# A change to a kernel

A Trainium2 kernel in raw Bass. Each change is traced through the code before it is run; then its result is given, and at the end why.

## The inputs

From the reference program:

~~~python
kernel_name = 'mk_perceiver_d4_seqx_r4_5959c8'
~~~

The reference program's inputs, by name, type and shape:

~~~text
x: float32 [16, 64, 256]
ctx_1024: float32 [16, 1601, 256]
mask_BxSxS2_bk0: bool [16, 64, 1601]
L0_xattn_w_q: float32 [256, 256]
L0_xattn_w_k: float32 [256, 256]
L0_xattn_w_v: float32 [256, 256]
L0_xattn_w_o: float32 [256, 256]
L0_attn_Wq: float32 [4, 256, 256]
L0_attn_bq: float32 [4, 256]
L0_attn_Wk: float32 [4, 256, 256]
L0_attn_bk: float32 [4, 256]
L0_attn_Wv: float32 [4, 256, 256]
L0_attn_bv: float32 [4, 256]
L0_attn_Wo: float32 [4, 256, 256]
L0_attn_bo: float32 [4, 256]
L0_attn_W1: float32 [4, 256, 1024]
L0_attn_b1: float32 [4, 1024]
L0_attn_W2: float32 [4, 1024, 256]
L0_attn_b2: float32 [4, 256]
L0_attn_ln1_s: float32 [4, 256]
L0_attn_ln1_b: float32 [4, 256]
L0_attn_ln2_s: float32 [4, 256]
L0_attn_ln2_b: float32 [4, 256]
L0_attn_lnf_s: float32 [256]
L0_attn_lnf_b: float32 [256]
L0_ffn_gate_w: float32 [8, 256]
L0_ffn_W1: float32 [8, 256, 256]
L0_ffn_b1: float32 [8, 256]
L0_ffn_W2: float32 [8, 256, 256]
L0_ffn_b2: float32 [8, 256]
L1_xattn_Wq: float32 [256, 256]
L1_xattn_Wk: float32 [256, 256]
L1_xattn_Wv: float32 [256, 256]
L1_xattn_gru_wih: float32 [768, 256]
L1_xattn_gru_whh: float32 [768, 256]
L1_xattn_gru_bih: float32 [768]
L1_xattn_gru_bhh: float32 [768]
L1_xattn_slot_norm_w: float32 [256]
L1_xattn_input_norm_w: float32 [256]
L1_attn_w_qkv: float32 [768, 256]
L1_attn_b_qkv: float32 [768]
L1_attn_w_o: float32 [256, 256]
L1_attn_b_o: float32 [256]
L1_ffn_integration_weight: float32 [256]
L1_ffn_mu: float32 [256]
L1_ffn_router_w1: float32 [256, 64]
L1_ffn_router_b1: float32 [64]
L1_ffn_router_w2: float32 [64, 8]
L1_ffn_router_b2: float32 [8]
L1_ffn_halt_w1: float32 [256, 64]
L1_ffn_halt_b1: float32 [64]
L1_ffn_halt_w2: float32 [64, 1]
L1_ffn_halt_b2: float32 [1]
L1_ffn_expert_w1: float32 [8, 512, 64]
L1_ffn_expert_b1: float32 [8, 64]
L1_ffn_expert_w2: float32 [8, 64, 768]
L1_ffn_expert_b2: float32 [8, 768]
L1_ffn_shared_w1: float32 [512, 64]
L1_ffn_shared_b1: float32 [64]
L1_ffn_shared_w2: float32 [64, 768]
L1_ffn_shared_b2: float32 [768]
L1_ffn_shared_weight: float32 []
L1_ffn_refine_w1: float32 [256, 512]
L1_ffn_refine_b1: float32 [512]
L1_ffn_refine_w2: float32 [512, 256]
L1_ffn_refine_b2: float32 [256]
L2_xattn_Wq: float32 [256, 256]
L2_xattn_Wkv: float32 [512, 256]
L2_xattn_Wo: float32 [256, 256]
L2_xattn_nbias: float32 [1]
L2_attn_Wq: float32 [256, 256]
L2_attn_bq: float32 [256]
L2_attn_Wk: float32 [256, 256]
L2_attn_bk: float32 [256]
L2_attn_Wv: float32 [256, 256]
L2_attn_bv: float32 [256]
L2_attn_Wo: float32 [256, 256]
L2_attn_bo: float32 [256]
L2_attn_projection: float32 [16, 64, 16]
L2_ffn_gate_w: float32 [16, 256]
L2_ffn_expert_bias: float32 [16]
L2_ffn_w_gate: float32 [16, 256, 256]
L2_ffn_w_up: float32 [16, 256, 256]
L2_ffn_w_down: float32 [16, 256, 256]
L2_ffn_shared_gate_w: float32 [256, 256]
L2_ffn_shared_up_w: float32 [256, 256]
L2_ffn_shared_down_w: float32 [256, 256]
L3_xattn_Wq: float32 [256, 256]
L3_xattn_bq: float32 [256]
L3_xattn_Wk: float32 [256, 256]
L3_xattn_bk: float32 [256]
L3_xattn_Wv: float32 [256, 256]
L3_xattn_bv: float32 [256]
L3_attn_W_attn: float32 [768, 256]
L3_attn_b_attn: float32 [768]
L3_attn_W_proj: float32 [256, 256]
L3_attn_b_proj: float32 [256]
L3_attn_rel_emb: float32 [32, 16]
L3_ffn_weight_q: int8 [256, 256]
L3_ffn_weight_scale: float32 [256]
L3_ffn_bias: float32 [256]
~~~

## The kernel

This version passes the check below. Parts that the changes do not touch are left out, as marked.

~~~python
from contextlib import ExitStack, contextmanager
import numpy as np
import concourse.bass as bass
from concourse import mybir
F32 = mybir.dt.float32
BF16 = mybir.dt.bfloat16
U8 = mybir.dt.uint8
I8 = mybir.dt.int8
I32 = mybir.dt.int32
U32 = mybir.dt.uint32
ACT = mybir.ActivationFunctionType
ALU = mybir.AluOpType
AX = mybir.AxisListType.X
P = 128
B = 16
S = 64
D = 256
KT = D // P
T = B * S // P
N = B * S
NH = 512
H = 16
DH = D // H
HPT = P // DH
PAIRS = H // 2
SK = 1601
CT = -(-SK // P)
LAST = SK - (CT - 1) * P
BANKFULS = [(c, min(NH, SK - c)) for c in range(0, SK, NH)]
CHUNK = -(-SK // len(BANKFULS))
CHUNKS = [(c, min(CHUNK, SK - c)) for c in range(0, SK, CHUNK)]
@contextmanager
def signals(nc, stage, names):
    held = [nc.alloc_semaphore(f"{stage}_{n}") for n in names.split()]
    yield held
    nc.clear_and_free_semaphores(held)
    nc.all_engine_barrier()
class Steps:
    def __init__(self, eng, sem):
        self.eng, self.sem, self.n = eng, sem, 0
    def done(self, ins):
        self.n += 1
        ins.then_inc(self.sem, 1)
    def wait(self):
        self.eng.wait_ge(self.sem, self.n)
class Env:
    pass
def keys_of(k):
    return P if k < CT - 1 else LAST
def load_all(sp, loads, sem):
    for dst, src in loads:
# ... lines 52 to 54 left out
def wview(ap):
    return ap.rearrange("(k p) n -> p k n", p=P)
def layernorm(nc, env, stage, src, nat, dst_T, affine=None, early=(), loads=()):
# ... lines 58 to 61 left out
            def _(sp):
                load_all(sp, early, affine_in)
                load_all(sp, loads, loaded)
# ... lines 65 to 114 left out
def turn_rows(nc, env, stage, nat, dst_T, loads=()):
# ... lines 116 to 118 left out
            def _(sp):
                load_all(sp, loads, loaded)
# ... lines 121 to 130 left out
            def _(dve):
                for half in range(2):
                    dve.wait_ge(turned, 2 * half + 2)
                    nc.vector.tensor_copy(dst_T[:, 1, half * NH:(half + 1) * NH],
                                          env.ps[:, 2 * half + 1, :]).then_inc(dve_out, 1)
            @block.scalar
            def _(act):
                for half in range(2):
                    act.wait_ge(turned, 2 * half + 1)
                    nc.scalar.copy(dst_T[:, 0, half * NH:(half + 1) * NH],
                                   env.ps[:, 2 * half, :]).then_inc(act_out, 1)
# ... lines 142 to 145 left out
            def _(pe):
                for t in range(T):
                    for f in range(KT):
                        last = nc.tensor.transpose(env.ps[:, t, f * P:(f + 1) * P],
                                                   src_T[:, f, t * P:(t + 1) * P], env.ident)
                    last.then_inc(turned, 1)
            @block.vector
            def _(dve):
                for t in range(T):
                    dve.wait_ge(turned, t + 1)
                    nc.vector.tensor_tensor(dst[:, t, :], dst[:, t, :], env.ps[:, t, 0:D],
                                            ALU.add).then_inc(added, 1)
def linear_T(nc, env, stage, parts, loads=()):
    groups = []
    for in_T, w, out_T, bias, func in parts:
# ... lines 161 to 173 left out
            def _(sp):
                load_all(sp, loads, loaded)
# ... lines 176 to 217 left out
def linear_rows(nc, env, stage, in_T, parts, loads=()):
# ... lines 219 to 222 left out
            def _(sp):
                load_all(sp, loads, loaded)
# ... lines 225 to 243 left out
def project_add(nc, env, stage, act_T, w, bias, dst, loads=(), also=None, scale=None):
# ... lines 245 to 249 left out
            def _(sp):
                load_all(sp, loads, loaded)
            @block.tensor
            def _(pe):
                for t in range(T):
                    for k in range(kts):
                        last = nc.tensor.matmul(env.ps[:, t, 0:D], act_T[:, k, t * P:(t + 1) * P],
                                                w[:, k, :], start=(k == 0), stop=(k == kts - 1))
                    last.then_inc(product, 1)
# ... lines 259 to 282 left out
    n_in, half = len(w_in), T // 2
# ... lines 284 to 339 left out
def context_heads(nc, env, stage, ctx, ctx_T, q_T, att_T, w_k, w_v, softmax, notmask=None,
                  nb=None):
    with ExitStack() as mem:
        def sb(name, shape, dt=F32):
            return mem.enter_context(nc.sbuf_tensor(f"{stage}_{name}", shape, dt))
        k_T = sb("k_T", [P, KT, SK])
        v = sb("v", [P, CT, D])
        q_bd = sb("q_bd", [P, KT, HPT, S])
        sc = sb("sc", [P, CT, H, S])
# ... lines 349 to 353 left out
        num, den = sb("num", [P, KT, S]), sb("den", [P, KT, S])
# ... lines 355 to 361 left out
            mask_in4 = sb("mask_in4", [P, CT, S // 4], I32)
            mask_u8 = mask_in4[:, :, :].bitcast(U8)
            cap = sb("cap", [P, CT, S])
        ps = env.ps
# ... lines 366 to 374 left out
        def take_keys(copy, g, bank):
            m, (at, n) = g // len(CHUNKS), CHUNKS[g % len(CHUNKS)]
            return copy(k_T[:, m, at:at + n], ps[:, bank, 0:n])
# ... lines 378 to 383 left out
        def take_values(copy, t):
            return copy(v[0:keys_of(t), t, :], ps[0:keys_of(t), t % 4, 0:D])
# ... lines 386 to 404 left out
        KG = KT * len(CHUNKS)
# ... lines 406 to 410 left out
                def _(sp):
                    if not softmax:
                        load_mask(sp, 0, mask_in)
                @block.gpsimd
                def _(pool):
                    for half in range(KT):
                        spread_queries(half, 0).then_inc(q_ready, 1)
                    if not softmax:
                        pool.wait_ge(mask_in, 32)
                        set_cap(pool, cap_ready)
# ... lines 421 to 441 left out
                def _(dve):
                    for t in range(1, CT, 2):
                        dve.wait_ge(v_product, t + 1)
                        take_values(nc.vector.tensor_copy, t).then_inc(v_dve, 1)
# ... lines 446 to 467 left out
                    def _(sp):
                        if not softmax:
                            load_mask(sp, (b + 1) % B, mask_in)
                        sp.dma_start(ctx_T[:, :, :], ctx[(b + 1) % B].rearrange(
                            "(k p) n -> p k n", p=P)).then_inc(next_ctx, 16)
                        sp.wait_ge(next_ctx, 16)
# ... lines 474 to 705 left out
def scoped(nc, name):
    mem = ExitStack()
    def sb(n, shape, dt=F32):
        return mem.enter_context(nc.sbuf_tensor(f"{name}_{n}", shape, dt))
    return mem, sb
def l0_xattn(nc, env, d):
    mem, sb = scoped(nc, "x0")
    with mem:
        wq, wk, wv, wo = (sb(n, [P, KT, D]) for n in ("wq", "wk", "wv", "wo"))
        q_T, att_T = sb("q_T", [P, KT, N]), sb("att_T", [P, KT, N])
        ctx_T = sb("ctx_T", [P, KT, SK])
# ... lines 717 to 723 left out
def l0_attn(nc, env, d):
    mem, sb = scoped(nc, "e0")
    FF = 4 * D
    FT = FF // P
    HALF = T // 2
    with mem:
        y = sb("y", [P, T, D])
        wq, wk, wv, wo = (sb(n, [P, KT, D]) for n in ("wq", "wk", "wv", "wo"))
# ... lines 732 to 736 left out
        q_T, qe_T, att_T = sb("q_T", [P, KT, N]), sb("qe_T", [P, KT, N]), sb("att_T", [P, KT, N])
# ... lines 738 to 767 left out
                def _(dve):
                    for t in range(T):
                        nc.vector.scalar_tensor_tensor(
                            out=y[:, t, :], in0=env.h[:, t, :], scalar=float(D) ** 0.5,
                            in1=pos[:, :], op0=ALU.mult, op1=ALU.add).then_inc(y_set, 1)
                @block.gpsimd
                def _(pool):
                    nc.gpsimd.memset(v_own[:, :, :, :, :], 0.0).then_inc(zeroed, 1)
                    pool.wait_ge(zeroed, 1)
                    for b in range(2):
                        nc.gpsimd.memset(v_own[b * S:(b + 1) * S, :, :, b, P:P + 1], 1.0
                                         ).then_inc(zeroed, 1)
# ... lines 780 to 796 left out
        at = {w[0:3]: g for g, w in enumerate(work)}
        def taken_by(engine, kind, i, j=0):
            return sum(w[3] == engine for w in work[:at[kind, i, j] + 1])
        def bank(kind, i, j=0):
# ... lines 801 to 1024 left out
                                nc.vector.tensor_scalar(den_T[:, :], bank("den", c, f), 1e-6,
                                                        None, ALU.add).then_inc(dve_out, 1)
# ... lines 1027 to 1102 left out
def l0_ffn(nc, env, d):
    E = 8
    CAP = int(1.25 * N / E)
    mem, sb = scoped(nc, "f0")
# ... lines 1107 to 1151 left out
                def _(act):
                    act.wait_ge(shifted, 1)
                    nc.scalar.activation(probs[:, :, :], probs[:, :, :], ACT.Exp).then_inc(exped, 1)
# ... lines 1155 to 1195 left out
def l1_xattn(nc, env, d):
    G3 = 3 * KT
    PAD = CT * P
    mem, sb = scoped(nc, "s1")
    with mem:
        wq, wk, wv = (sb(n, [P, KT, D]) for n in ("wq", "wk", "wv"))
# ... lines 1202 to 1206 left out
        ctx_T = [sb(f"ctx_T{r}", [P, 2, KT, PAD]) for r in range(2)]
# ... lines 1208 to 1214 left out
        att = sb("att", [P, 2, CT, S])
        top, tot = sb("top", [P, 2, CT]), sb("tot", [P, 2, CT])
        rden = sb("rden", [P, 1])
# ... lines 1218 to 1220 left out
        ps = env.ps
# ... lines 1222 to 1234 left out
                             d["ctx_T"][row].rearrange("(k p) n -> p k n", p=P)).then_inc(sem, 16)
# ... lines 1236 to 1284 left out
                def _(sp):
                    sp.wait_ge(cleared, 4)
                    for row in range(2):
                        sp.dma_start(ctx_n[0][0:LAST, row, CT - 1, 0:D],
                                     d["ctx"][row, (CT - 1) * P:SK, :]).then_inc(loaded, 16)
                    sp.wait_ge(loaded, 2 * 16)
# ... lines 1291 to 1300 left out
                def _(act):
                    for t in range(CT):
                        square_act(0, t).then_inc(squared_act, 1)
                        act.wait_ge(squared_act, t + 1)
                @block.vector
                def _(dve):
                    for t in range(CT):
                        square_dve(0, t).then_inc(squared_dve, 1)
                        dve.wait_ge(squared_dve, t + 1)
# ... lines 1310 to 1313 left out
                    def _(sp):
                        load_context(sp, 1 - r, next_pair, next_in)
                    @block.scalar
                    def _(act):
                        nc.scalar.activation(rms[:, :, :], ssq[:, :, :], ACT.Sqrt, scale=1.0 / D,
                                             bias=env.eps6[:, 0:1]).then_inc(rms_ready, 1)
# ... lines 1320 to 1551 left out
def self_attention(nc, env, stage, w, b_col, b_row, att_T, scale, bias, per_head, sb):
    q_T, k_T, v_nat = sb("q_T", [P, KT, N]), sb("k_T", [P, KT, N]), sb("v_nat", [P, T, D])
    q_own, v_own = sb("q_own", [P, KT, 2 * P]), sb("v_own", [P, 2, D])
    k_bd = sb("k_bd", [P, 2, KT, HPT, P])
    sc, p_T = sb("sc", [P, 2, H, P]), sb("p_T", [P, 2, H, P])
    top, tot = sb("top", [P, 2, H]), sb("tot", [P, 2, H])
    halves = sb("halves", [P, KT, P])
    ps = env.ps
# ... lines 1560 to 1575 left out
            def _(dve):
                for ins in place(nc.vector, 0):
                    ins.then_inc(placed, 1)
    with nc.Fori(0, T // 2) as i:
        with signals(nc, f"{stage}_at", "own taken placed s_done top_ready exped normed p_turned "
# ... lines 1581 to 1583 left out
            with nc.Block() as block:
                @block.gpsimd
                def _(pool):
                    pool.wait_ge(s_done, 8)
                    for ins in place(nc.gpsimd, (i + 1) % (T // 2)):
                        ins.then_inc(placed, 1)
# ... lines 1590 to 1633 left out
                def _(dve):
                    steps = Steps(dve, own)
                    for j in range(2):
                        for g in range(4):
                            hs = slice(4 * g, 4 * g + 4)
                            dve.wait_ge(s_done, 4 * j + g + 1)
# ... lines 1640 to 1652 left out
                    for j in range(2):
                        for g in range(4):
                            hs = slice(4 * g, 4 * g + 4)
                            dve.wait_ge(exped, H * j + 4 * g + 4)
# ... lines 1657 to 1679 left out
def l1_attn(nc, env, d):
    mem, sb = scoped(nc, "a1")
    with mem:
        w, wo = sb("w", [P, KT, 3 * D]), sb("wo", [P, KT, D])
        b_col, b_row = sb("b_col", [P, 2 * KT]), sb("b_row", [P, 2, D])
        att_T = sb("att_T", [P, KT, N])
# ... lines 1686 to 1693 left out
def l1_ffn(nc, env, d):
    E, HD, ITERS, G = 8, 64, 2, 4
    STEP = 4
    mem, sb = scoped(nc, "g1")
    with mem:
# ... lines 1699 to 1727 left out
        ps = env.ps
# ... lines 1729 to 1764 left out
        with signals(nc, "g1_route", "own logits shifted exped neg state picked turned turned_out "
# ... lines 1766 to 1768 left out
            with nc.Block() as block:
                @block.sync
                def _(sp):
                    load_all(sp, later, loaded)
                @block.gpsimd
                def _(pool):
                    nc.gpsimd.memset(vel[:, :, :], 0.0).then_inc(state, 1)
                    nc.gpsimd.memset(cv_T[:, KT:2 * KT, :], 0.0).then_inc(state, 1)
                    nc.gpsimd.tensor_copy(cur[:, :, :], env.h[:, :, :]).then_inc(state, 1)
                    nc.gpsimd.tensor_copy(cv_T[:, 0:KT, :], env.h_T[:, :, :]).then_inc(state, 1)
# ... lines 1779 to 1806 left out
                def _(act):
# ... lines 1808 to 1811 left out
                    for n in range(0, 4 * G, 2):
                        act.wait_ge(spread, n + 1)
                        nc.scalar.copy(mask_part(n), ps[:, n % 8, :]).then_inc(act_out, 1)
# ... lines 1815 to 1851 left out
        with nc.Fori(0, ITERS):
# ... lines 1853 to 1858 left out
                    def _(pe):
                        for t in range(T):
                            last = nc.tensor.matmul(ps[:, 0, t:t + 1], r_T[:, 0, t * P:(t + 1) * P],
                                                    hw2[:, 0, :], start=True, stop=True)
                        last.then_inc(product, 1)
                    @block.scalar
                    def _(act):
                        act.wait_ge(own, 1)
                        nc.scalar.activation(halt[:, :], halt[:, :], ACT.Tanh, scale=0.5
                                             ).then_inc(exped, 1)
# ... lines 1869 to 1877 left out
            with nc.Fori(0, T // STEP) as i:
                with signals(nc, "g1_step", "own taken masked ctrl emptied logged used "
# ... lines 1880 to 1882 left out
                    with nc.Block() as block:
                        @block.gpsimd
                        def _(pool):
                            nc.gpsimd.tensor_copy(sh_own[:, :], sh_T[:, 0, group]
                                                  ).then_inc(taken, 1)
                            for j in range(STEP):
# ... lines 1889 to 1891 left out
                                for k in range(2):
                                    nc.gpsimd.tensor_tensor(hm[:, j % 2, k, :, :],
                                                            hid_T[:, :, tile],
                                                            masks[:, k, :, tile],
                                                            ALU.mult).then_inc(masked, 1)
# ... lines 1897 to 1901 left out
                        def _(pe):
                            for j in range(STEP):
                                cols = slice(j * P, (j + 1) * P)
                                for s in range(3):
# ... lines 1906 to 1910 left out
                                    if s:
                                        pe.wait_ge(masked, 2 * j + s)
# ... lines 1913 to 1929 left out
                        def _(act):
                            for j in range(STEP):
# ... lines 1932 to 1934 left out
                                for s in range(3):
# ... lines 1936 to 1939 left out
                                    nc.scalar.activation(th[:, r, s, :, :], pair, ACT.Tanh,
                                                         scale=0.5)
# ... lines 1942 to 1945 left out
                                nc.scalar.activation(lg[:, r, :, :], lg[:, r, :, :], ACT.Exp,
                                                     scale=-1.0).then_inc(logged, 1)
# ... lines 1948 to 2001 left out
                                    nc.vector.scalar_tensor_tensor(
                                        out=state.squeeze(1), in0=acc[:, n, :],
                                        scalar=halt[:, tile], in1=state.squeeze(1),
                                        op0=ALU.mult, op1=ALU.add).then_inc(new_state, 1)
                                dve.wait_ge(new_state, 2 * j + 2)
            turn_rows(nc, env, "g1_cur", cur, cv_T[:, 0:KT])
# ... lines 2008 to 2035 stand in the diff
    with mem:
        wq, wk, wv, wo = (sb(n, [P, KT, D]) for n in ("wq", "wk", "wv", "wo"))
        b_rows = sb("b_rows", [P, 4, D])
        proj = sb("proj", [P, KT, HPT, F])
        qk, v_aug = sb("qk", [P, 2, T, D]), sb("v_aug", [P, T, PAIRS, 2 * DH + 1])
        sq, ssq = sb("sq", [P, 2, T, D]), sb("ssq", [P, 2, T * H])
        q_T, k_T = sb("q_T", [P, KT, N]), sb("k_T", [P, KT, N])
        qf_T, kf = sb("qf_T", [P, PAIRS, N]), sb("kf", [P, T, H * F])
        kv = sb("kv", [P, 2, 2, PAIRS, 2 * DH + 2])
        nrm, att_T = sb("nrm", [P, T, H]), sb("att_T", [P, KT, N])
        ps = env.ps
# ... lines 2047 to 2058 left out
        with signals(nc, "a2_norm", "own sum std normed placed") as (
                own, summed, std_ready, normed, placed):
            with nc.Block() as block:
                @block.gpsimd
                def _(pool):
# ... lines 2064 to 2068 left out
                    nc.gpsimd.memset(v_aug[:, :, :, 2 * DH:2 * DH + 1], 1.0).then_inc(placed, 1)
                @block.scalar
                def _(act):
                    for n in range(2):
                        act.wait_ge(summed, n + 1)
                        nc.scalar.activation(ssq[:, n, :], ssq[:, n, :], ACT.Sqrt,
                                             bias=env.zero[:, 0:1]).then_inc(std_ready, 1)
# ... lines 2076 to 2121 left out
                def _(dve):
                    for g in range(0, len(groups), 2):
                        dve.wait_ge(product, g + 1)
                        nc.vector.tensor_scalar(target(*groups[g]), ps[:, g % 8, :], 0.0, 0.1,
                                                ALU.max, ALU.add).then_inc(dve_out, 1)
# ... lines 2127 to 2136 left out
        with signals(nc, "a2_lin", "own kv_done placed2 o_done o_taken") as (
                own, kv_done, kv_placed, o_done, o_taken):
            with nc.Block() as block:
                @block.tensor
                def _(pe):
                    def key_values(t):
                        if t >= 2:
                            pe.wait_ge(kv_placed, 4 * (t - 1))
                        for b in range(2):
                            rows = slice(b * S, (b + 1) * S)
# ... lines 2147 to 2169 left out
                def _(dve):
# ... lines 2171 to 2187 left out
                    def divide(t):
# ... lines 2189 to 2197 left out
                        nc.vector.tensor_tensor(
# ... lines 2199 to 2201 left out
                            .broadcast_to([P, PAIRS, 2, DH]), ALU.mult).then_inc(o_taken, 1)
# ... lines 2203 to 2209 left out
def l2_ffn(nc, env, d):
    E, TOP, ROUTE_SCALE = 16, 8, 2.826
    mem, sb = scoped(nc, "f2")
    with mem:
        gate, bias = sb("gate", [P, KT, E]), sb("bias", [P, E])
        wg, wu, wd = (sb(n, [P, KT, D]) for n in ("wg", "wu", "wd"))
        scores, sel = sb("scores", [P, T, E]), sb("sel", [P, T, E])
# ... lines 2217 to 2219 left out
        ps = env.ps
# ... lines 2221 to 2238 left out
                def _(act):
                    act.wait_ge(logits, 1)
                    nc.scalar.activation(scores[:, :, :].rearrange("p t e -> p (t e)"),
                                         ps[:, 0, 0:T * E], ACT.Sigmoid).then_inc(exped, 1)
# ... lines 2243 to 2279 left out
def l3_xattn(nc, env, d):
    SCALE = float(D / H) ** 0.5
    mem, sb = scoped(nc, "x3")
    with mem:
        wq, wk, wv = (sb(n, [P, KT, D]) for n in ("wq", "wk", "wv"))
        bq, bk, bv = sb("bq", [P, KT]), sb("bk", [P, KT]), sb("bv", [P, D])
        q_T, q2_T, att_T = (sb(n, [P, KT, N]) for n in ("q_T", "q2_T", "att_T"))
# ... lines 2287 to 2289 left out
        sc, p_T = sb("sc", [P, SK]), sb("p_T", [P, CT, P])
        small, u_n = sb("small", [P, 4]), sb("u_n", [P, D])
        ps = env.ps
# ... lines 2293 to 2303 left out
        def attend(r, pair):
            ctx_T, ctx_n = ctx_Ts[r], ctx_ns[r]
            with signals(nc, f"x3_at{r}", "next_in own q_in s_done shift_ready exped "
# ... lines 2307 to 2309 left out
                with nc.Block() as block:
                    @block.sync
                    def _(sp):
                        row = (2 * pair + 2) % B
                        load_all(sp, [(ctx_Ts[1 - r][:, b, :, :], wview(d["ctx_T"][row + b]))
                                      for b in range(2)] + row_loads(1 - r, row), next_in)
                    @block.tensor
                    def _(pe):
# ... lines 2318 to 2329 left out
                        last.then_inc(s_done, 1)
# ... lines 2331 to 2354 left out
                    def _(act):
                        cols = bass.ds(pair * P, P)
                        nc.scalar.copy(q_own[:, :, :], q2_T[:, :, cols]).then_inc(q_in, 1)
                        nc.scalar.copy(q0_own[:, :, :], q_T[:, :, cols]).then_inc(q_in, 1)
# ... lines 2359 to 2370 left out
                    def _(dve):
                        steps = Steps(dve, own)
                        dve.wait_ge(s_done, 1)
# ... lines 2374 to 2402 left out
def l3_attn(nc, env, d):
    NB = 32
    mem, sb = scoped(nc, "a3")
    with mem:
        w, wo = sb("w", [P, KT, 3 * D]), sb("wo", [P, KT, D])
        b_col, b_row = sb("b_col", [P, 2 * KT]), sb("b_row", [P, 2, D])
        att_T, bias = sb("att_T", [P, KT, N]), sb("bias", [P, H, P])
        onehot, rel_bd = sb("onehot", [P, S // 4, P]), sb("rel_bd", [P, 4, H])
        causal = sb("causal", [P, P])
        ps = env.ps
# ... lines 2413 to 2418 left out
        with signals(nc, "a3_bias", "zeroed table product placed own") as (
                zeroed, table, product, placed, own):
            with nc.Block() as block:
                @block.gpsimd
                def _(pool):
                    nc.gpsimd.memset(rel_bd[:, :, :], 0.0).then_inc(zeroed, 1)
                @block.sync
                def _(sp):
                    sp.wait_ge(zeroed, 1)
                    for r in range(4):
                        sp.dma_start(rel_bd[r * NB:(r + 1) * NB, r, :],
                                     d["L3_attn_rel_emb"]).then_inc(table, 16)
# ... lines 2431 to 2439 left out
                def _(dve):
                    steps = Steps(dve, own)
                    dve.wait_ge(product, 1)
                    for half in range(2):
                        for b in range(2):
                            at = b * S + 32 * half
# ... lines 2446 to 2454 left out
def l3_ffn(nc, env, d):
    MAGIC = 1.5 * 2.0 ** 23
    mem, sb = scoped(nc, "q3")
    with mem:
        w8, w16 = sb("w8", [P, KT, D // 4], I32), sb("w16", [P, KT, D], BF16)
        wscale, bias = sb("wscale", [P, D]), sb("bias", [P, D])
        amax, scale = sb("amax", [P, T]), sb("scale", [P, T])
# ... lines 2462 to 2464 left out
        ps = env.ps
# ... lines 2466 to 2469 left out
        with signals(nc, "q3", "own cast quantised turned x_out product out_ready") as (
                own, cast, quantised, turned, x_out, product, out_ready):
            with nc.Block() as block:
                @block.scalar
                def _(act):
                    nc.scalar.copy(w16[:, :, :], w8[:, :, :].bitcast(I8)).then_inc(cast, 1)
                    nc.scalar.copy(ident16[:, :], env.ident).then_inc(cast, 1)
# ... lines 2477 to 2542 left out
def constants():
    p = np.arange(P)[:, None]
    c = np.arange(P)[None, :]
    ident = (p == c)
    parts = {
        "ident": ident,
        "ones": np.ones((P, P)),
# ... lines 2550 to 2555 stand in the diff
        "iota8": np.tile(np.arange(8), (P, 1)),
        "valid_last": np.repeat(p < LAST, P, 1),
        "cross": np.where(p // S == c // S, 0.0, -1e30),
        "which_head": (p // S == c[:, 0:2]),
        "tenth": np.full((P, 1), 0.1),
# ... lines 2561 to 2563 left out
    at, where, arrays = 0, {}, []
    for name, a in parts.items():
        arrays.append(np.asarray(a, np.float32))
        where[name] = (at, at + a.shape[1])
        at += a.shape[1]
    return np.ascontiguousarray(np.concatenate(arrays, 1)), where
def build(nc, d, out, where, names):
    with ExitStack() as mem:
        def sb(name, shape, dt=F32):
            return mem.enter_context(nc.sbuf_tensor(name, shape, dt))
        env = Env()
        env.x = sb("x", [P, T, D])
        env.h = sb("h", [P, T, D])
        env.h_T = sb("h_T", [P, KT, N])
        env.rows = sb("rows", [P, T, D])
        env.bn, env.mv = sb("bn", [P, T, 6]), sb("mv", [P, T, 2])
        env.std, env.rstd = sb("std", [P, T]), sb("rstd", [P, T])
        consts = sb("consts", [P, d["consts"].shape[1]])
        env.ident = consts[:, where["ident"][0]:where["ident"][1]]
# ... lines 2583 to 2588 stand in the diff
        env.iota8 = consts[:, where["iota8"][0]:where["iota8"][1]]
        env.valid_last = consts[:, where["valid_last"][0]:where["valid_last"][1]]
        env.cross = consts[:, where["cross"][0]:where["cross"][1]]
        env.which_head = consts[:, where["which_head"][0]:where["which_head"][1]]
        env.tenth = consts[:, where["tenth"][0]:where["tenth"][1]]
        env.zero = consts[:, where["zero"][0]:where["zero"][1]]
        env.eps5 = consts[:, where["eps5"][0]:where["eps5"][1]]
        env.eps6 = consts[:, where["eps6"][0]:where["eps6"][1]]
        env.ps = mem.enter_context(nc.psum_tensor("ps", [P, 8, NH], F32))
        with signals(nc, "start", "x_in consts_in") as (x_in, consts_in):
            with nc.Block() as block:
                @block.sync
                def _(sp):
                    sp.dma_start(env.x[:, :, :], d["x"].rearrange("(t b) s n -> (b s) t n", b=2)
                                 ).then_inc(x_in, 16)
                    sp.dma_start(consts[:, :], d["consts"]).then_inc(consts_in, 16)
                    sp.wait_ge(x_in, 16)
                    sp.wait_ge(consts_in, 16)
# ... lines 2607 to 2611 left out
                def _(sp):
                    sp.dma_start(out.rearrange("(t b) s n -> (b s) t n", b=2), env.x[:, :, :]
                                 ).then_inc(stored, 16)
                    sp.wait_ge(stored, 16)
def arrange(inputs):
# ... lines 2617 to 2628 left out
    a["L0_ffn_gate_w"] = np.ascontiguousarray(a["L0_ffn_gate_w"].T)
    columns("L0_ffn_b1")
    a["L0_ffn_b1"] = np.ascontiguousarray(np.swapaxes(a["L0_ffn_b1"], 0, 1))
    for name in ("L1_xattn_gru_wih", "L1_xattn_gru_whh",
                 "L1_attn_w_qkv", "L1_attn_w_o", "L2_xattn_Wq", "L2_xattn_Wkv", "L2_xattn_Wo",
                 "L2_ffn_gate_w", "L3_xattn_Wq", "L3_xattn_Wv", "L3_attn_W_attn",
                 "L3_attn_W_proj", "L3_ffn_weight_q"):
# ... lines 2636 to 2641 stand in the diff
        np.transpose(a["L1_ffn_expert_w1"], (1, 0, 2))).reshape(2 * D, -1)
    a["L1_ffn_expert_w2"] = a["L1_ffn_expert_w2"].reshape(-1, 3 * D)
    a["L1_ffn_expert_b1"] = a["L1_ffn_expert_b1"].reshape(-1)
    a["L1_ffn_shared_weight"] = a["L1_ffn_shared_weight"].reshape(1)
    columns("L1_ffn_expert_b1")
    columns("L1_ffn_refine_b1")
    proj = np.transpose(a["L2_attn_projection"], (0, 2, 1)).reshape(KT, P, 1, 64)
    a["proj_rows"] = np.ascontiguousarray(np.transpose(
# ... lines 2650 to 2668 left out
    at = np.arange(P)
# ... lines 2670 to 2674 left out
    half = D // 2
# ... lines 2676 to 2679 left out
def kernel(**inputs):
# ... lines 2681 to 2685 left out
    d = {n: nc.dram_tensor(f"in_{n}", a.shape, mybir.dt.from_np(a.dtype),
                           kind="ExternalInput").ap() for n, a in arrays.items()}
# ... lines 2688 to 2691 left out
~~~

## The check

Each version is built for the chip and then run in the instruction-level simulator with its race detector on. The run must end, and the outputs must be finite and agree with the reference within bounds. A version can fail by a data race, a semaphore race, a deadlock, NaN or inf, wrong values, a read of memory that it has not written, or a refusal by the build. The simulator fills memory that was never written with NaN and refuses most reads of bytes that still belong to an earlier tile.

## Change 1, to the kernel above

~~~diff
--- before.py
+++ after.py
@@ -2008,28 +2008,339 @@
             turn_rows(nc, env, "g1_vel", vel, cv_T[:, KT:2 * KT])
         linear_T(nc, env, "g1_ref", [(cv_T[:, 0:KT], fw1, hid_T, fb1, "gelu")])
         project_add(nc, env, "g1_out", hid_T, fw2, fb2[:, :], env.x, also=env.h, scale=iw[:, :])
+def sparse_context(nc, env, stage, d, ctx_T, q_T, att, w_k, w_v, nb, sb):
+    UNITS = [list(range(t, min(t + 2, CT))) for t in range(0, CT, 2)]
+    NU, LAG, RING = len(UNITS), 2, 4
+    NC = len(CHUNKS)
+    KG, VG = KT * NC, NU
+    k_T = [sb(f"k_T{r}", [P, KT, SK]) for r in range(2)]
+    v1 = [sb(f"v1{r}", [P, CT, H, 2 * DH]) for r in range(2)]
+    sc = [sb(f"sc{s}", [P, 4, KT, 2, 2, S]) for s in range(RING)]
+    q_bd = [sb(f"q_bd{r}", [P, KT, 2, S]) for r in range(2)]
+    mask_in4 = sb("mask_in4", [P, CT, S // 4], I32)
+    mask_u8 = mask_in4[:, :, :].bitcast(U8)
+    cap = [sb(f"cap{r}", [P, CT, S]) for r in range(2)]
+    u_sb, rden = sb("u_sb", [P, 4 * S]), sb("rden", [P, 4 * S])
+    ps = env.ps
+    score_banks = ps[:, 0:4, :].rearrange("p r (h j q) -> p r h j q", h=4, j=2)
+    UNIT_BANK = 4
+    def filler_bank(f):
+        return 5 + f % 3
+    def fillers(row):
+        steps = [[("k", row, u), ("v", row, u)] for u in range(NU)]
+        steps[NU - 1].insert(0, ("k", row, KG - 1))
+        steps[NU - 1][0], steps[NU - 1][1] = steps[NU - 1][1], steps[NU - 1][0]
+        return steps
+    order = [f for step in fillers(0) for f in step]
+    plan = {}
+    for row in range(B):
+        for u in range(NU):
+            step = []
+            if row > 0 and u == LAG:
+                step.append(("den", row - 1, 0))
+            if row + 1 < B:
+                step += fillers(row + 1)[u]
+            plan[row, u] = step
+            order += step
+    order.append(("den", B - 1, 0))
+    number = {f: n for n, f in enumerate(order)}
+    def k_count(row, g):
+        return row * KG + g + 1
+    def v_count(row, g):
+        return row * VG + g + 1
+    def units_before(row, u):
+        return row * NU + u
+    def chunk_of(g):
+        return CHUNKS[g // KT]
+    def keys_needed(u):
+        end = min((UNITS[u][-1] + 1) * P, SK)
+        return KT * (1 + max(c for c, (at, n) in enumerate(CHUNKS) if at < end))
+    def unit_keys(u):
+        return [(j, t, keys_of(t)) for j, t in enumerate(UNITS[u])]
+    names = ("ctx_in mask_in own cap_ready q_ready ones_set s_done masked squared pv_done k_done "
+             "k_taken v_done v_taken u_taken den_done att_out")
+    with signals(nc, stage, names) as (
+            ctx_in, mask_in, own, cap_ready, q_ready, ones_set, s_done, masked, squared, pv_done,
+            k_done, k_taken, v_done, v_taken, u_taken, den_done, att_out):
+        with nc.Block() as block:
+            @block.sync
+            def _(sp):
+                for row in range(B):
+                    if row > 0:
+                        if row > 1:
+                            sp.wait_ge(k_done, k_count(row - 2, KG - 1))
+                            sp.wait_ge(v_done, v_count(row - 2, VG - 1))
+                        sp.dma_start(ctx_T[row % 2][:, :, :], wview(d["ctx_T"][row])
+                                     ).then_inc(ctx_in, 16)
+                        sp.wait_ge(cap_ready, 4 * row)
+                    sp.dma_start(mask_in4[:, 0:CT - 1, :],
+                                 d["mask_T"][row, 0:(CT - 1) * P, :].rearrange(
+                                     "(t p) s -> p t s", p=P)).then_inc(mask_in, 16)
+                    sp.dma_start(mask_in4[0:LAST, CT - 1, :], d["mask_T"][row, (CT - 1) * P:SK, :]
+                                 ).then_inc(mask_in, 16)
+                sp.wait_ge(mask_in, 32 * B)
+                sp.wait_ge(ctx_in, 16 * (B - 1))
+            @block.gpsimd
+            def _(pool):
+                for r in range(2):
+                    nc.gpsimd.memset(v1[r][:, :, :, DH:2 * DH], 1.0).then_inc(ones_set, 1)
+                parts = ((P, slice(0, CT - 1)), (LAST, slice(CT - 1, CT)))
+                for row in range(B):
+                    r = row % 2
+                    if row > 1:
+                        pool.wait_ge(s_done, units_before(row - 1, 0))
+                        pool.wait_ge(masked, units_before(row - 1, 0))
+                    for half in range(KT):
+                        nc.gpsimd.tensor_tensor(
+                            q_bd[r][:, half, :, :],
+                            q_T[:, half, row * S:(row + 1) * S].unsqueeze(1).broadcast_to(
+                                [P, 2, S]),
+                            env.parity.unsqueeze(2).broadcast_to([P, 2, S]), ALU.mult
+                        ).then_inc(q_ready, 1)
+                    pool.wait_ge(mask_in, 32 * (row + 1))
+                    for rows, ts in parts:
+                        nc.gpsimd.tensor_scalar(cap[r][0:rows, ts, :], mask_u8[0:rows, ts, :],
+                                                -3e38, 3e38, ALU.mult, ALU.add
+                                                ).then_inc(cap_ready, 1)
+                    pool.wait_ge(cap_ready, 4 * row + 2)
+                    for rows, ts in parts:
+                        nc.gpsimd.tensor_scalar(cap[r][0:rows, ts, :], cap[r][0:rows, ts, :],
+                                                nb[0:rows, 1:2], None, ALU.add
+                                                ).then_inc(cap_ready, 1)
+            @block.tensor
+            def _(pe):
+                def filler(f):
+                    kind, row, g = f
+                    n = number[f]
+                    bank = filler_bank(n)
+                    if n >= 3:
+                        old, old_row, old_g = order[n - 3]
+                        if old == "k":
+                            pe.wait_ge(k_taken, k_count(old_row, old_g))
+                        elif old == "v":
+                            pe.wait_ge(v_taken, v_count(old_row, old_g))
+                        else:
+                            pe.wait_ge(att_out, 2 * old_row + 2)
+                    if kind in "kv" and g == 0 and row > 0:
+                        pe.wait_ge(ctx_in, 16 * row)
+                    if kind == "k":
+                        m, (at, width) = g % KT, chunk_of(g)
+                        for k in range(KT):
+                            last = nc.tensor.matmul(ps[:, bank, 0:width],
+                                                    w_k[:, k, m * P:(m + 1) * P],
+                                                    ctx_T[row % 2][:, k, at:at + width],
+                                                    start=(k == 0), stop=(k == KT - 1))
+                        last.then_inc(k_done, 1)
+                    elif kind == "v":
+                        for j, t, keys in unit_keys(g):
+                            for k in range(KT):
+                                last = nc.tensor.matmul(
+                                    ps[0:keys, bank, j * D:(j + 1) * D],
+                                    ctx_T[row % 2][:, k, t * P:t * P + keys], w_v[:, k, :],
+                                    start=(k == 0), stop=(k == KT - 1))
+                        last.then_inc(v_done, 1)
+                    else:
+                        pe.wait_ge(u_taken, row + 1)
+                        nc.tensor.matmul(ps[:, bank, 0:4 * S], env.den_rows, u_sb[:, :],
+                                         start=True, stop=True).then_inc(den_done, 1)
+                def scores(row, u):
+                    r = row % 2
+                    if u == 0:
+                        pe.wait_ge(q_ready, KT * (row + 1))
+                    pe.wait_ge(k_taken, row * KG + keys_needed(u))
+                    if units_before(row, u):
+                        pe.wait_ge(masked, units_before(row, u))
+                    for j, t, keys in unit_keys(u):
+                        for half in range(KT):
+                            for g in range(4):
+                                rows = slice(32 * g, 32 * g + 32)
+                                last = nc.tensor.matmul(
+                                    score_banks[0:keys, g, 2 * half:2 * half + 2, j, :],
+                                    k_T[r][rows, half, t * P:t * P + keys],
+                                    q_bd[r][rows, half, :, :], start=True, stop=True,
+                                    skip_group_check=True)
+                    last.then_inc(s_done, 1)
+                def values(row, u):
+                    r, slot = row % 2, sc[units_before(row, u) % RING]
+                    pe.wait_ge(squared, units_before(row, u) + 1)
+                    pe.wait_ge(v_taken, v_count(row, u))
+                    if row == 0 and u == 0:
+                        pe.wait_ge(ones_set, 2)
+                    if u == 0 and row > 0:
+                        pe.wait_ge(u_taken, row)
+                    for j, t, keys in unit_keys(u):
+                        for c in range(4):
+                            for g in range(4):
+                                h = 4 * c + g
+                                last = nc.tensor.matmul(
+                                    ps[32 * g:32 * g + 32, UNIT_BANK, c * S:(c + 1) * S],
+                                    v1[r][0:keys, t, h, :],
+                                    slot[0:keys, h % 8 // 2, h // 8, h % 2, j, :],
+                                    start=(t == 0 and c == 0), stop=(t == CT - 1),
+                                    skip_group_check=True)
+                    last.then_inc(pv_done, 1)
+                for step in fillers(0):
+                    for f in step:
+                        filler(f)
+                for n in range(B * NU):
+                    row, u = divmod(n, NU)
+                    scores(row, u)
+                    if n >= LAG:
+                        values(*divmod(n - LAG, NU))
+                    for f in plan[row, u]:
+                        filler(f)
+                for n in range(B * NU - LAG, B * NU):
+                    values(*divmod(n, NU))
+                filler(("den", B - 1, 0))
+            @block.scalar
+            def _(act):
+                def take_keys(f):
+                    _, row, g = f
+                    m, (at, width) = g % KT, chunk_of(g)
+                    act.wait_ge(k_done, k_count(row, g))
+                    if row > 1 and g == 0:
+                        act.wait_ge(s_done, units_before(row - 1, 0))
+                    nc.scalar.copy(k_T[row % 2][:, m, at:at + width],
+                                   ps[:, filler_bank(number[f]), 0:width]).then_inc(k_taken, 1)
+                def square(row, u):
+                    n = units_before(row, u)
+                    slot = sc[n % RING]
+                    act.wait_ge(masked, n + 1)
+                    keys = unit_keys(u)[-1][2]
+                    x = slot[0:keys].rearrange("p r m h j q -> p (r m h) (j q)")[
+                        :, :, 0:len(UNITS[u]) * S]
+                    nc.scalar.activation(x, x, ACT.Square, scale=DH ** -0.5,
+                                         bias=nb[0:keys, 0:1]).then_inc(squared, 1)
+                for step in fillers(0):
+                    for f in step:
+                        if f[0] == "k":
+                            take_keys(f)
+                for n in range(B * NU):
+                    row, u = divmod(n, NU)
+                    if u == LAG - 1 and row > 0:
+                        act.wait_ge(pv_done, units_before(row, 0))
+                        if row > 1:
+                            act.wait_ge(att_out, 2 * (row - 1))
+                        nc.scalar.copy(u_sb[:, :], ps[:, UNIT_BANK, 0:4 * S]).then_inc(u_taken, 1)
+                    square(row, u)
+                    for f in plan[row, u]:
+                        if f[0] == "k":
+                            take_keys(f)
+                act.wait_ge(pv_done, units_before(B, 0))
+                act.wait_ge(att_out, 2 * (B - 1))
+                nc.scalar.copy(u_sb[:, :], ps[:, UNIT_BANK, 0:4 * S]).then_inc(u_taken, 1)
+            @block.vector
+            def _(dve):
+                steps = Steps(dve, own)
+                def take_values(f):
+                    _, row, g = f
+                    bank, r = filler_bank(number[f]), row % 2
+                    ts, keys = UNITS[g], unit_keys(g)[-1][2]
+                    dve.wait_ge(v_done, v_count(row, g))
+                    if row > 1:
+                        dve.wait_ge(pv_done, units_before(row - 2, g) + 1)
+                    nc.vector.tensor_copy(
+                        v1[r][0:keys, ts[0]:ts[-1] + 1, :, 0:DH],
+                        ps[0:keys, bank, 0:len(ts) * D].rearrange("p (t h e) -> p t h e",
+                                                                  t=len(ts), h=H)
+                    ).then_inc(v_taken, 1)
+                def mask(row, u):
+                    n, ts = units_before(row, u), UNITS[u]
+                    slot, keys = sc[n % RING], unit_keys(u)[-1][2]
+                    dve.wait_ge(s_done, n + 1)
+                    if u == 0:
+                        dve.wait_ge(cap_ready, 4 * (row + 1))
+                    if n >= RING:
+                        dve.wait_ge(pv_done, n - RING + 1)
+                    width = len(ts) * S
+                    bounds = cap[row % 2][0:keys, ts[0]:ts[-1] + 1, :].rearrange("p t q -> p (t q)")
+                    nc.vector.scalar_tensor_tensor(
+                        out=slot[0:keys].rearrange("p r m h j q -> p (r m h) (j q)")[:, :, 0:width],
+                        in0=score_banks[0:keys].rearrange("p r h j q -> p (r h) (j q)"
+                                                          )[:, :, 0:width],
+                        scalar=nb[0:keys, 1:2],
+                        in1=bounds.unsqueeze(1).broadcast_to([keys, H, width]),
+                        op0=ALU.max, op1=ALU.min).then_inc(masked, 1)
+                def divide(f):
+                    _, row, _ = f
+                    bank = filler_bank(number[f])
+                    dve.wait_ge(den_done, row + 1)
+                    steps.done(nc.vector.tensor_scalar(rden[:, :], ps[:, bank, 0:4 * S], 1e-32,
+                                                       None, ALU.add))
+                    steps.wait()
+                    steps.done(nc.vector.reciprocal(rden[:, :], rden[:, :]))
+                    steps.wait()
+                    for n, part in enumerate(att):
+                        cols = slice(2 * n * S, 2 * (n + 1) * S)
+                        nc.vector.tensor_tensor(
+                            part[:, :, row * S:(row + 1) * S],
+                            u_sb[:, cols].rearrange("p (c q) -> p c q", c=2),
+                            rden[:, cols].rearrange("p (c q) -> p c q", c=2), ALU.mult
+                        ).then_inc(att_out, 1)
+                for step in fillers(0):
+                    for f in step:
+                        if f[0] == "v":
+                            take_values(f)
+                for n in range(B * NU):
+                    row, u = divmod(n, NU)
+                    mask(row, u)
+                    for f in plan[row, u]:
+                        if f[0] == "v":
+                            take_values(f)
+                        elif f[0] == "den":
+                            divide(f)
+                divide(("den", B - 1, 0))
+def project_blocks(nc, env, stage, blocks, w, dst):
+    with signals(nc, stage, "product added") as (product, added):
+        with nc.Block() as block:
+            @block.tensor
+            def _(pe):
+                for t in range(T):
+                    for k, rows in enumerate(blocks):
+                        last = nc.tensor.matmul(env.ps[:, t, 0:D], rows[:, t * P:(t + 1) * P],
+                                                w[:, k, :], start=(k == 0),
+                                                stop=(k == len(blocks) - 1))
+                    last.then_inc(product, 1)
+            @block.vector
+            def _(dve):
+                for t in range(T):
+                    dve.wait_ge(product, t + 1)
+                    nc.vector.tensor_tensor(dst[:, t, :], dst[:, t, :], env.ps[:, t, 0:D], ALU.add
+                                            ).then_inc(added, 1)
 def l2_xattn(nc, env, d):
     mem, sb = scoped(nc, "x2")
     with mem:
-        wq, wk, wv, wo = (sb(n, [P, KT, D]) for n in ("wq", "wk", "wv", "wo"))
-        q_T, att_T, nb = sb("q_T", [P, KT, N]), sb("att_T", [P, KT, N]), sb("nb", [P, 2])
+        wq, wk, wv = (sb(n, [P, KT, D]) for n in ("wq", "wk", "wv"))
+        wo = sb("wo", [P, 4, D])
+        q_T, nb = sb("q_T", [P, KT, N]), sb("nb", [P, 2])
         kv = wview(d["L2_xattn_Wkv"])
-        ctx_T = sb("ctx_T", [P, KT, SK])
-        layernorm(nc, env, "x2_ln", env.x, env.h, env.h_T, loads=[
-            (ctx_T[:, :, :], wview(d["ctx_T"][0])),
-            (wq[:, :, :], wview(d["L2_xattn_Wq"])), (wk[:, :, :], kv[:, :, 0:D]),
-            (wv[:, :, :], kv[:, :, D:2 * D]), (wo[:, :, :], wview(d["L2_xattn_Wo"])),
-            (nb[:, 0:1], d["L2_xattn_nbias"].partition_broadcast(P))])
-        with signals(nc, "x2_nb", "ready") as (ready,):
-            with nc.Block() as block:
-                @block.vector
-                def _(dve):
-                    nc.vector.tensor_scalar(nb[:, 1:2], nb[:, 0:1], -float(DH) ** 0.5, None,
-                                            ALU.mult).then_inc(ready, 1)
-        linear_T(nc, env, "x2_q", [(env.h_T, wq, q_T, None, None)])
-        context_heads(nc, env, "x2", d["ctx_T"], ctx_T, q_T, att_T, wk, wv, softmax=False,
-                      notmask=d["mask_T"], nb=nb)
-        project_add(nc, env, "x2_o", att_T, wo, None, env.x)
+        with ExitStack() as inner:
+            def sbi(n, shape, dt=F32):
+                return inner.enter_context(nc.sbuf_tensor(f"x2_{n}", shape, dt))
+            ctx_T = [sbi(f"ctx_T{r}", [P, KT, SK]) for r in range(2)]
+            with signals(nc, "x2_pad", "cleared") as (cleared,):
+                with nc.Block() as block:
+                    @block.vector
+                    def _(dve):
+                        nc.vector.memset(wo[:, :, :], 0.0).then_inc(cleared, 1)
+            layernorm(nc, env, "x2_ln", env.x, env.h, env.h_T, loads=[
+                (ctx_T[0][:, :, :], wview(d["ctx_T"][0])),
+                (wq[:, :, :], wview(d["L2_xattn_Wq"])), (wk[:, :, :], kv[:, :, 0:D]),
+                (wv[:, :, :], kv[:, :, D:2 * D]),
+                (nb[:, 0:1], d["L2_xattn_nbias"].partition_broadcast(P))]
+                + [(wo[32 * g:32 * g + DH, :, :], d["x2_wo"][g]) for g in range(4)])
+            with signals(nc, "x2_nb", "ready") as (ready,):
+                with nc.Block() as block:
+                    @block.vector
+                    def _(dve):
+                        nc.vector.tensor_scalar(nb[:, 1:2], nb[:, 0:1], -float(DH) ** 0.5, None,
+                                                ALU.mult).then_inc(ready, 1)
+            linear_T(nc, env, "x2_q", [(env.h_T, wq, q_T, None, None)])
+            att = [x[:, :, :].rearrange("p t d -> p (t d)").rearrange("p (c n) -> p c n", c=2)
+                   for x in (env.h, env.rows)]
+            sparse_context(nc, env, "x2", d, ctx_T, q_T, att, wk, wv, nb, sbi)
+        project_blocks(nc, env, "x2_o", [part[:, c, :] for part in att for c in range(2)], wo,
+                       env.x)
 def l2_attn(nc, env, d):
     F = 64
     mem, sb = scoped(nc, "a2")
@@ -2550,6 +2861,7 @@
         "same_head": (p // DH == c // DH),
         "own_head": (p // S == c[:, 0:2 * DH] // DH),
         "head_of": (p // DH == c[:, 0:HPT]),
+        "den_rows": (p // 32 == c // 32) & (p % 32 == DH),
         "excluded": np.where(p <= c[:, 0:S], -3e38, 0.0),
         "parity": (p // DH % 2 == c[:, 0:2]),
         "zero": np.zeros((P, 1)),
@@ -2583,6 +2895,7 @@
         env.ones = consts[:, where["ones"][0]:where["ones"][1]]
         env.same_head = consts[:, where["same_head"][0]:where["same_head"][1]]
         env.own_head = consts[:, where["own_head"][0]:where["own_head"][1]]
+        env.den_rows = consts[:, where["den_rows"][0]:where["den_rows"][1]]
         env.head_of = consts[:, where["head_of"][0]:where["head_of"][1]]
         env.excluded = consts[:, where["excluded"][0]:where["excluded"][1]]
         env.parity = consts[:, where["parity"][0]:where["parity"][1]]
@@ -2636,6 +2949,8 @@
         a[name] = np.ascontiguousarray(a[name].T)
     for name in ("slot_norm_w", "input_norm_w", "gru_bih", "gru_bhh"):
         columns("L1_xattn_" + name)
+    wo = a.pop("L2_xattn_Wo").reshape(4, 4, DH, D)
+    a["x2_wo"] = np.ascontiguousarray(np.transpose(wo, (1, 2, 0, 3)))
     a["L1_attn_b_qk"] = a["L1_attn_b_qkv"][0:2 * D]
     columns("L1_attn_b_qk")
     a["L1_ffn_expert_w1"] = np.ascontiguousarray(
~~~

### Trace

1. Hunks in order.
 - New `sparse_context`: tensors `k_T`, `v1`, `q_bd`, `cap` and `ctx_T` doubled, `sc` in four slots; PSUM banks 0-3 (scores), 4 (values), 5-7 (fillers); 17 semaphores; one Block over all 16 rows.
 - New `project_blocks`: banks 0-7, four blocks of `wo`.
 - `l2_xattn`: `wo` is `[P, 4, D]`, cleared then loaded; `att` is views of `env.h` and `env.rows`; inner scope `sbi`.
 - Constant `den_rows` and its `env` view.
 - `arrange`: `L2_xattn_Wo` becomes `x2_wo`.

2. Sizes. CT=13, LAST=65, NU=7. CHUNK=401 gives four chunks, so KG=8 and VG=7. `fillers` adds `("k", row, 7)` at the front of step 6 and swaps, giving k6, k7, v6; k runs 0..7 in order.

3. Does it fit? Bytes per partition: wq/wk/wv 6144, wo 4096, q_T 8192, nb 8, ctx_T 25616, k_T 25616, v1 53248, sc 32768, q_bd 2048, mask 832, cap 6656, u_sb and rden 2048: 167272. The printed env tensors are about 33088 plus consts of about 888 columns, 3552. The total is near 203900 of about 212,800, leaving about 9 KB, so the printed sum fits.

4. Score layout. `q_bd` keeps head parity c, and rows `32g` of `half` hold heads 8·half+2g+c. They go to bank g, index 2·half+c. `values` reads `h % 8 // 2, h // 8, h % 2`, the same place. Row tile g always writes bank g, so two row tiles never share a bank. Each score matmul has `start=True` and nothing accumulates, so cleared bits lose nothing.

5. Bank 4: `start=(t == 0 and c == 0)` for each g. The Trainium skill's PSUM page says a first matmul clears the bits of the bank in the quadrants it writes; each g owns one quadrant, so c=1..3 at t=0 find clear bits and overwrite. At t=12 the group ends. The accumulation is right.

6. Output layout. `v1` columns 16..31 are ones, so row 32g+16 is the denominator; `den_rows` spreads it over the quadrant. Head 4c+g sits at column block c. `reshape(4, 4, DH, D)` with `(1, 2, 0, 3)` gives `[g, e, c, D]`, which matches `wo[32g:32g+DH]`. The spare wo rows are zero from `memset`, ahead of the loads in an earlier Block, and the spare att rows are finite because of `1e-32`.

7. Mask arithmetic: excluded gives -3e38+3e38=0, plus nb[1]; max then min leaves the floor, whose square is zero. Allowed gives 3e38. Whether mask bytes mark excluded keys is in left-out lines; the old call named the same data `notmask`.

8. PSUM reuse. `scores` n waits `masked` n. A filler n waits for the taker of filler n-3, in the same bank. `values(row, 0)` waits `u_taken` row, and `u_taken` follows `pv_done` 7·row. The den filler's bank is released by `att_out` 2·row+2. No two engines meet in a bank.

9. Slot reuse. `mask` n waits `pv_done` n-3. `take_keys` row 2, g 0 waits `s_done` 7, all of row 0. `take_values` row 2 waits `pv_done` g+1. Pool row 2 waits `s_done` and `masked` 7 before `q_bd[0]` and `cap[0]`. `u_sb` for row index 2 waits `att_out` 2, after den 0 was read. These buffers are protected.

10. Deadlock? At n=8 (row 1, u=1): PE runs scores(1,1), then values(0,6), needing `squared` 7, already issued by ACT. ACT waits `pv_done` 7, copies u_sb, then squares 8. At n=9 PE runs scores(1,2), values(1,0) with `u_taken` 1 and `squared` 8, then den 0. DVE masks unit 9, then divides. Next filler k(2,2) waits on the filler three back, already taken in step 1; k(2,3) waits `att_out` 2, which divide gives. The tail has values 110 and 111, the u_sb copy, den 15. No cycle appears.

11. Mask loads: row r is issued after `cap_ready >= 4 * row`, and pool raised that only after `mask_in` 32·r. So only one row's two DMAs are in flight, and the wait takes their full sum. This stream is ordered.

12. Context loads: is the same true of `ctx_in`? SP at row 1 issues ctx_T[1] with no wait on it, then waits `cap_ready` 4, which pool reaches from the row 0 mask alone. SP issues the row 1 mask. At row 2 it waits `k_done` k_count(0,7)=8 and `v_done` 7. Those are the row 0 prologue fillers, and `if kind in "kv" and g == 0 and row > 0` gives them no `ctx_in` wait. SP then issues ctx_T[0] for row 2, again `.then_inc(ctx_in, 16)`.

13. Does any line put the row 1 load's completion before that issue? `sp` has `wait_ge(ctx_in, ...)` only after the loop. PE's first wait on `ctx_in` is before k(1,0), after the row 0 fillers, and nothing that SP waits on for row 2 comes after it. So both DMAs can be in flight with `ctx_in` at 0, while PE waits `ctx_in >= 16`.

14. A middle trip: row 8 is issued after `k_done` for row 6, whose filler waited `ctx_in` 96. That proves loads 1..6 landed; load 7 may still be flying beside load 8. PE then waits for 112, which a share of each can fill. The pattern recurs on every later row.

15. Does one queue order them? The Trainium skill's DMA page says completion is not FIFO per issuing engine, and that two DMAs in flight on one semaphore let a wait for the earlier total pass before it has landed. PE would then read `ctx_T[1]` before its bytes arrive. The WAR side, overwriting ctx_T[0], is safe by `k_done` and `v_done`.

16. `project_blocks` reads `att` after the Block ended, with waits per t. The DVE add follows `product`. Nothing is wrong there.

17. Weighing: layout, space, banks and progress all hold on the printed lines. The one open fault is `ctx_in`: the increments of loads r and r+1 are unordered, and the wait for 16·r can be met by either. It stands from row 1 on, whatever the timing, as an ordering defect. The consequent read of unlanded context is the same fault seen later. The forecast is that a semaphore race is reported.

Verdict before the run: it fails with a semaphore race (chance of passing: 27 in 100).

### Result

The version failed with a semaphore race.

~~~text
SemaphoreRace: PE (I-6914) waits for semaphore $100 x2_ctx_in >= 16, which can be met by SP (I-6588) (incremented it to 16) and also by SP (I-6594) (incremented it to 32): on hardware the wait may pass after either.
~~~

## Trying a fix

Steps 12 to 15 found this fault: I-6588 is SP's row 1 load, I-6594 its row 2 load, and PE's I-6914 wait for 16 on `x2_ctx_in` precedes k(1,0). SP must await `16 * (row - 1)` before issuing load `row`, ordering every later pair too.

~~~diff
--- before.py
+++ after.py
@@ -2069,4 +2069,5 @@
                     if row > 0:
                         if row > 1:
+                            sp.wait_ge(ctx_in, 16 * (row - 1))
                             sp.wait_ge(k_done, k_count(row - 2, KG - 1))
                             sp.wait_ge(v_done, v_count(row - 2, VG - 1))
~~~

At row 2 SP waits for 16, at row 15 for 224: exactly the loads already issued, so the wait needs no new event and adds no cycle. Each later increment is then ordered after those that PE's wait counts. The mask stream already has such an order through `cap_ready`. The remaining risk is a second fault in left-out lines or in numerics, which the first error hid; the printed lines show none. Chance of passing: 88 in 100.

The patched version passed the check.

The pass confirms that awaiting load `row - 1` before issuing load `row` is enough for the check; the patched version was not run on a chip. It cures the fault rather than quieting it: every uncounted increment now follows the counted ones. It gives up having two context loads in flight, which the change allowed, though both `ctx_T` buffers stay. The printed lines show no other place to mend.

## Why change 1 failed

A wait for a count is safe if each increment outside that count is ordered after the wait, or after the increments counted. Before the change, `sp.wait_ge(next_ctx, 16)` followed each single load.

A chip is exposed too (not run). The Trainium skill's DMA page reports stale reads on trn2 where two DMAs shared a semaphore; PE could multiply unlanded `ctx_T[1]` bytes.

The trace in hindsight. The forecast was right. Steps 12 and 13 decided it, by listing what SP waits on before the row 2 load and finding no completion of load 1 among them. Step 14 is false in "That proves loads 1..6 landed": load 7 is issued after row 5's `k_done` and `v_done`, so it can be in flight during the wait for 96 and supply part of that count; 96 proves only 96 increments. The byte sum of 167272, KG=8, VG=7 and the filler order in step 10 recount correctly; the 888 constant columns rest in part on left-out lines. Step 7 left the mask polarity to unprinted lines. The patched version settles that doubt for the check, along with space, progress and layout, since the patch leaves those lines alone.

To carry over. When per-stage loads with their own wait become a running stream on one semaphore, check that something the issuer waits on proves load r complete before load r+1 is issued. If two buffers may fill at once and each is awaited on its own, they need separate semaphores. Loads that are always awaited together, by a wait for their full sum, may share one, as the two mask loads of a row do.
